# A change to a kernel

A Trainium2 kernel in raw Bass. Each change is traced through the code before it is run; then its result is given, and at the end why.

## The inputs

The reference program's inputs, by name, type and shape:

~~~text
x: float32 [32, 112, 256]
ctx_1024: float32 [32, 375, 256]
g_xattn: float32 [1]
g_ffn: float32 [1]
L0_xattn_Wq: float32 [256, 256]
L0_xattn_bq: float32 [256]
L0_xattn_Wk: float32 [256, 256]
L0_xattn_bk: float32 [256]
L0_xattn_Wv: float32 [256, 256]
L0_xattn_bv: float32 [256]
L0_xattn_Wo: float32 [256, 256]
L0_xattn_bo: float32 [256]
L0_ffn_Wq: float32 [256, 256]
L0_ffn_bq: float32 [256]
L0_ffn_Wk: float32 [256, 256]
L0_ffn_bk: float32 [256]
L0_ffn_Wv: float32 [256, 256]
L0_ffn_bv: float32 [256]
L0_ffn_Wo: float32 [256, 256]
L0_ffn_bo: float32 [256]
L0_ffn_gW: float32 [256, 8]
L0_ffn_gb: float32 [8]
L0_ffn_W1: float32 [8, 256, 512]
L0_ffn_b1: float32 [8, 512]
L0_ffn_W2: float32 [8, 512, 256]
L0_ffn_b2: float32 [8, 256]
L0_ffn_ln1_g: float32 [256]
L0_ffn_ln1_b: float32 [256]
L0_ffn_ln2_g: float32 [256]
L0_ffn_ln2_b: float32 [256]
~~~

## The kernel

This version passes the check below. Parts that the changes do not touch are left out, as marked.

~~~python
import concourse.bass as bass
from concourse import mybir
from contextlib import ExitStack
F32 = mybir.dt.float32
I32 = mybir.dt.int32
U32 = mybir.dt.uint32
BF16 = mybir.dt.bfloat16
ALU = mybir.AluOpType
ACT = mybir.ActivationFunctionType
AX_X = mybir.AxisListType.X
NB, T, D = 32, 112, 256
S = 375
H, HD = 16, 16
P = 128
# ... lines 15 to 24 left out
DMA = 16
E = 8
F = 512
FC = F // P
TOP = 2
ROWS = 32
RT = P // ROWS
RH = ROWS // HD
U = DC * RH
QUAD = RT * U * T
SENT, AT_GATE, AT_BACK = D + 2, D, D + 1
# ... lines 36 to 43 stand in the diff
def index_of(step):
    return int(step[len(kind_of(step)):] or 0)
class Plan:
    def __init__(self, items, peeled, body, lag, order, pools):
# ... lines 48 to 61 left out
class Written(Plan):
    def __init__(self, items, lag, order, pools, begin, end, first, last, once=""):
# ... lines 64 to 67 left out
        for s in first:
            self.add(s, done)
        for b in range(begin, end):
            for s, ahead in order:
                assert b - lag[s[0]] + ahead == done[s]
                self.add(s, done)
        for s in last:
            self.add(s, done)
        assert all(n == (1 if s[0] in once else items) for s, n in done.items())
        self.starts = {}
        for use in self.program:
# ... lines 79 to 83 left out
    def add(self, step, done):
# ... lines 85 to 89 left out
class Turn:
    def __init__(self, plan, base, p=None, only=None):
        self.plan, self.base, self.p, self.only = plan, base, p, only
# ... lines 93 to 98 left out
    def item(self, stage, times=1, plus=0):
        const = (self.base - self.plan.lag[stage]) * times + plus
        return const if self.p is None else self.p * (self.plan.body * times) + const
    def later(self, stage, lag):
        return self.base - self.plan.lag[stage] >= lag
# ... lines 104 to 108 left out
    def count(self, step, plus=1):
# ... lines 110 to 119 left out
DEEP = {"A": 3, "C": 2}
# ... lines 121 to 139 left out
LAST = """
# ... lines 141 to 156 left out
    E.out B.s2 M.mT F.load B.pv1 C.v C.yT E.norm B.s0 A.v1 E.gate E.out F.res B.pv2 X.max C.qk0 E.pick F.oN E.rank
    B.s1 B.pv0 C.v F.aT F.shift B.s2 X.mT F.out E.norm B.pv1 E.copy F.norm E.send D.s B.pv2 C.qk1 D.pv C.bias C.yT
    E.gate F.oN E.oN X.max E.aT F.aT E.pick F.res C.qk0 X.mT F.out F.load E.copy E.out D.s E.rank C.bias E.norm
    F.norm C.qk1 C.v D.pv E.oN X.max C.yT E.aT E.gate F.shift E.send C.qk0 C.bias X.mT E.out E.norm E.send D.s C.qk1
    E.pick E.rank D.pv E.gate E.oN E.pick E.copy E.copy E.rank X.max E.aT X.mT E.out E.send D.s E.norm C.v D.pv
    E.gate E.oN E.pick E.aT E.rank F.shift E.copy E.out E.copy E.norm E.send E.gate E.pick E.rank E.send""".split()
BEGIN, END = 8, 26
ATTENTION = Written(
    NB, {"S": 1, "W": 2, "N": 0, "A": 1, "M": 1, "B": 2, "F": 3, "C": 4, "X": 5, "D": 5, "E": 6},
    ORDER,
    {"bank": (3, {"A.k", "A.v", "A.xT", "A.q", "M.mT", "F.oN", "F.aT", "F.out", "C.yT", "C.qk", "C.v",
                  "X.mT", "W.gate", "W.fold", "E.oN", "E.aT", "E.out", "E.rank", "D.pv"}),
# ... lines 169 to 171 left out
TR = 6
EXPERTS = Plan(NT, 9, TR, {"A": 0, "B": 1, "D": 2}, ["A.x", "B.hT", "D.y"], {})
JT = NB * T // P
JR = 4
JOIN = Plan(JT, 8, JR, {"A": 0, "B": 1}, ["A.add", "B.norm"], {})
X1_PARTS = 4
assert JT % X1_PARTS == 0
def build(nc, io):
    ctx = ExitStack()
    with ctx:
        def sb(name, shape, dt=F32):
            return ctx.enter_context(nc.sbuf_tensor(name, shape, dt))
        def sem(name):
            return ctx.enter_context(nc.semaphore(name))
        ident = sb("ident", [P, P])
# ... lines 187 to 191 left out
        tile_no = sb("tile_no", [P, 1], I32)
# ... lines 193 to 202 left out
        gates = sb("gates", [P, 2])
        tanh_g = sb("tanh_g", [P, 2])
        gate_w = sb("gate_w", [P, DC, E])
        gate_b = sb("gate_b", [P, E])
# ... lines 207 to 213 stand in the diff
        below = sb("below", [P, P], BF16)
        ones = sb("ones", [P, P], BF16)
        count_up = sb("count_up", [P, E], I32)
        expert_ids = sb("expert_ids", [P, E])
        region_of = sb("region_of", [P, E])
# ... lines 219 to 225 stand in the diff
        turned_w, ones_w = hidden_w[:, 0, 0:DC * D].rearrange("p (c n) -> p c n", n=D), hidden_w[:, 1, 0:P]
        rows_bank, hidden_bank, output_bank = [banks[0], sums], [banks[1], banks[2]], [quad[:, i, :] for i in range(2)]
        join_bank = [banks[0], banks[1], banks[2], sums]
        scope = ExitStack()
        def sb(name, shape, dt=F32):
            return scope.enter_context(nc.sbuf_tensor(name, shape, dt))
# ... lines 232 to 258 left out
        xm = sb("xm", [T, 2, TOP, SENT])
# ... lines 260 to 267 left out
        top_exp = sb("top_exp", [T, TOP])
        top_ids = sb("top_ids", [T, TOP])
        top_expert = sb("top_expert", [T, 8], U32)
        chosen = sb("chosen", [T, TOP, E])
        chosen_any = sb("chosen_any", [T, E], BF16)
        rows_here = sb("rows_here", [T, E])
        rows_pick = sb("rows_pick", [T, TOP, E])
        route = sb("route", [T, TOP])
        send_row = sb("send_row", [T, 2, TOP], U32)
# ... lines 277 to 279 left out
        counts = sb("counts", [P, E])
        tiles_i = sb("tiles_i", [P, E], I32)
        tiles = sb("tiles", [P, E])
        tiles_end = sb("tiles_end", [P, E])
        ones_f = sb("ones_f", [P, E])
        tile_f = sb("tile_f", [P, 1])
        past = sb("past", [P, E])
        count_step = sb("count_step", [P, E])
# ... lines 288 to 293 stand in the diff
        tile_w = sb("tile_w", [P, 2, DC, F])
# ... lines 295 to 301 stand in the diff
        join_stats = sb("join_stats", [P, 2, 6])
        join_moments = sb("join_moments", [P, JR, 2])
        join_inv = sb("join_inv", [P, JR, 1])
# ... lines 305 to 313 left out
        sent = [sem(f"sent{i}") for i in range(2)]
        moe_loaded = sem("moe_loaded")
        output_b_loaded = sem("output_b_loaded")
# ... lines 317 to 327 stand in the diff
        table_ready = sem("table_ready")
        tile_loaded = [sem(f"tile_loaded{i}") for i in range(TR)]
        out_stored = [sem(f"out_stored{i}") for i in range(2)]
# ... lines 331 to 346 left out
        vset = sem("vset")
# ... lines 348 to 351 left out
        rows_zeroed = sem("rows_zeroed")
        consts = sem("consts")
# ... lines 354 to 365 left out
        RINGS_SET = 2 * (DEEP["A"] + DEEP["C"])
# ... lines 367 to 391 left out
        def attention_over(eng):
            for k in range(2):
                eng.wait_ge(sent[k], NB // 2 * DMA * TOP)
                eng.wait_ge(x1_stored[k], NB // 2 * DMA)
        def keys_over(eng):
            eng.wait_ge(made["A.k"], NB * DC)
            eng.wait_ge(made["A.v"], NB * 2)
            eng.wait_ge(made["B.s"], NB * ATTENTION.repeats["B.s"])
        def experts_over(eng):
            for k in range(2):
                eng.wait_ge(out_stored[k], (NT + 1 - k) // 2 * DMA)
        block = ctx.enter_context(nc.Block())
        @block.sync
        def _(sp):
            def square(w, a):
                return sp.dma_start(w[:, :, :], a.rearrange("(c p) n -> p c n", p=P))
            def column(b, a):
                return sp.dma_start(b[:, :], a.rearrange("(c p) -> p c", p=P), allow_slow_non_contiguous=True)
            def row(b, a):
                return sp.dma_start(b[:, :], a.partition_broadcast(P))
            def load_output_w(half):
                for e in range(E):
                    sp.dma_start(output_w[half][:, :, e * D:(e + 1) * D],
                                 io["output_w"][e, half * F // 2:(half + 1) * F // 2, :].rearrange("(c p) d -> p c d", p=P)
                                 ).then_inc(output_w_loaded, DMA)
            def move(t):
                for step in t.steps():
                    s = step[0]
                    if step == "N.load":
                        n, k = t.item("N"), t.slot("N")
                        if t.later("N", 2):
                            sp.wait_ge(normed["N"], t.item("N", 1, -1))
                        sp.dma_start(x_in[:, k, :], io["x"][bass.ds(n * T, T), :]).then_inc(x_loaded[k], DMA)
                        if t.later("N", 2):
                            sp.wait_ge(made["A.k"], t.item("N", 2, -2))
                            sp.wait_ge(made["A.v"], t.item("N", 2, -2))
                        sp.dma_start(ctxT[:, k, :, :], io["ctxT"][bass.ds(n * P, P), :, :]).then_inc(ctx_loaded[k], DMA)
                    elif step == "F.load":
                        n, k = t.item("F"), t.slot("F")
                        if t.later("F", 2):
                            sp.wait_ge(taken["F.out"], t.item("F", 1, -1))
                        sp.dma_start(x_res[:, k, :], io["x"][bass.ds(n * T, T), :]).then_inc(res_loaded[k], DMA)
                    elif step == f"B.pv{NSC - 1}" and t.p is None and t.item("B") == NB - 1:
# ... lines 435 to 448 stand in the diff
                        sp.dma_start(kept_rows(n, AT_X1), x1_shift[:, k, :]).then_inc(x1_stored[k], DMA)
            def load_weights(stage):
                if stage == "K":
                    square(wxk, io["wxk"]).then_inc(w_loaded["K"], DMA)
                    column(bxk, io["bxk"]).then_inc(w_loaded["K"], DMA)
                if stage == "Q":
                    square(wxq, io["wxq"]).then_inc(w_loaded["Q"], DMA)
                    column(bxq, io["bxq"]).then_inc(w_loaded["Q"], DMA)
                if stage == "V":
                    square(wxv, io["wxv"]).then_inc(w_loaded["V"], DMA)
                if stage == "B":
                    square(wxo, io["wxo"]).then_inc(w_loaded["B"], DMA)
                    column(bxv, io["bxv"]).then_inc(w_loaded["B"], DMA)
                    row(bxo, io["bxo"]).then_inc(w_loaded["B"], DMA)
                    sp.dma_start(gates[:, 0:1], io["g_xattn"].partition_broadcast(P)).then_inc(w_loaded["B"], DMA)
                    sp.dma_start(gates[:, 1:2], io["g_ffn"].partition_broadcast(P)).then_inc(w_loaded["B"], DMA)
                if stage == "C":
                    for w, a in ((wso, "wso"), (wsq, "wsq"), (wsk, "wsk"), (wsv, "wsv")):
                        sp.dma_start(w[:, :, 0:D], io[a].rearrange("(c p) n -> p c n", p=P)).then_inc(w_loaded["C"], DMA)
                    for b, a in ((bsq, "bsq"), (bsk, "bsk"), (bsv, "bsv"), (bso_column, "bso"), (ln1_g_column, "ln1_g"),
                                 (ln1_b_column, "ln1_b")):
                        column(b, io[a]).then_inc(w_loaded["C"], DMA)
                    for b, a in ((bso, "bso"), (gate_b, "gate_b"), (ln1_g, "ln1_g"), (ln1_b, "ln1_b"),
                                 (ln2_g, "ln2_g"), (ln2_b, "ln2_b")):
                        row(b, io[a]).then_inc(w_loaded["C"], DMA)
                    sp.dma_start(gate_w[:, :, :], io["gate_w"].rearrange("(c p) e -> p c e", p=P)).then_inc(w_loaded["C"], DMA)
            def turn(t):
                move(t)
                n = t.item("N")
                if t.only != "N.load":
# ... lines 479 to 484 stand in the diff
                    for e in range(2 * (n - 6), 2 * (n - 6) + 2):
                        sp.dma_start(hidden_w[:, :, e * F:(e + 1) * F],
                                     io["hidden_w"][e].rearrange("(c p) f -> p c f", p=P)).then_inc(moe_loaded, DMA)
                        sp.dma_start(hidden_b[:, :, e:e + 1], io["hidden_b"][e].rearrange("(c p one) -> p c one", p=P, one=1),
                                     allow_slow_non_contiguous=True).then_inc(moe_loaded, DMA)
                if 6 + E // 2 <= n < 6 + E:
                    for e in range(2 * (n - 6) - E, 2 * (n - 6) - E + 2):
# ... lines 492 to 497 stand in the diff
                if t.active("A"):
                    n, k = t.item("A"), t.slot("A", TR)
                    first = sp.value_load(table[0:1, bass.ds(n + NT, 1)], min_val=0, max_val=E * REGION - P)
                    if t.later("A", TR):
                        sp.wait_ge(tile_done, t.item("A", 1, 1 - TR))
                    sp.dma_start(tile_in[:, k, :], io["sent"][bass.ds(first, P), :]).then_inc(tile_loaded[k], DMA)
            EXPERTS.run(sp, expert_turn)
            experts_over(sp)
            def join_turn(t):
                if t.active("A"):
                    n, k = t.item("A"), t.slot("A", JR)
                    if t.later("A", JR):
                        sp.wait_ge(join_added, t.item("A", 1, 1 - JR))
                    sp.dma_start(join_in[:, k, :, :], kept[bass.ds(n * P, P), 0:TOP, :]).then_inc(join_loaded[k], DMA)
            JOIN.run(sp, join_turn)
        @block.gpsimd
        def _(pool):
            pool.memset(ident[:, :], 0.0).then_inc(zeroed, 1)
            pool.memset(below[:, :], 1.0).then_inc(zeroed, 1)
            pool.memset(ones[:, :], 1.0).then_inc(zeroed, 1)
            pool.memset(mask[:, :], 0.0).then_inc(zeroed, 1)
            pool.memset(minus_ones[:, :], -1.0).then_inc(consts, 1)
            pool.memset(minus_half[:, :], -0.5).then_inc(consts, 1)
            pool.wait_ge(zeroed, 4)
            pool.wait_ge(consts, 2)
            for i in range(RT):
                pool.memset(mask[i * ROWS:i * ROWS + HD, 0:1], 1.0).then_inc(masked, 1)
            pool.wait_ge(masked, RT)
            pool.affine_select(out=ident[:, :], in_=ident[:, :], compare_op=ALU.not_equal, fill=1.0, base=0,
                               pattern=[[-1, P]], channel_multiplier=1).then_inc(consts, 1)
            pool.affine_select(out=below[:, :], in_=below[:, :], compare_op=ALU.is_gt, fill=0.0, base=0,
# ... lines 529 to 535 stand in the diff
                               pattern=[[-1, U], [-ROWS, RT]], channel_multiplier=1).then_inc(rows_zeroed, 1)
# ... lines 537 to 542 stand in the diff
                    if s == "E":
                        pool.wait_ge(gained, t.item(s, 2))
                        pool.wait_ge(logits_made, t.item(s))
                    else:
# ... lines 547 to 549 left out
            def turn(t):
                for step in t.steps():
# ... lines 552 to 555 left out
                    elif step == "F.res":
# ... lines 557 to 560 left out
                        pool.tensor_tensor(x_res[:, k, :], x_res[:, k, :], bxo[0:T, :], ALU.add).then_inc(res_shifted, 1)
                    elif step == "F.shift":
# ... lines 563 to 568 left out
                        pool.tensor_tensor(x1_shift[:, k, :], x1[:, k, :], ln2_shift[0:T, :], ALU.add).then_inc(shifted, 1)
                    elif step == "C.bias":
# ... lines 571 to 576 left out
                        pool.tensor_tensor(y_bias[:, t.slot("C", 3), :], y[:, k, :], bso[0:T, :],
                                           ALU.add).then_inc(y_biased, 1)
                    elif step == "E.send":
                        n, k = t.item("E"), t.slot("E")
# ... lines 581 to 588 stand in the diff
                    elif step == "F.norm":
                        invert(t, "F")
            ATTENTION.run(pool, turn)
# ... lines 592 to 598 stand in the diff
                        ap=take_back[:, k, :], axis=0), in_=tile_out[:, k, :], in_offset=None).then_inc(out_stored[k], DMA)
            EXPERTS.run(pool, expert_turn)
            def join_turn(t):
                if t.active("B"):
# ... lines 603 to 610 left out
        def _(act):
            act.wait_ge(consts, 2)
# ... lines 613 to 630 left out
            def turn(t):
# ... lines 632 to 637 left out
                for step in t.steps():
# ... lines 639 to 652 left out
                    elif kind == "A.v":
                        if t.item("A") == 0:
                            act.wait_ge(vset, RINGS_SET)
# ... lines 656 to 687 left out
                    elif step == "E.copy":
                        act.wait_ge(gained, t.item("E", 2, 2))
                        if t.later("E", 2):
                            act.wait_ge(sent[k], t.dmas("E", 0, TOP))
                        act.activation(xm[:, k, 1, 0:D], xm[:, k, 0, 0:D], ACT.Copy).then_inc(xm_copied, 1)
                    elif step == "E.gate":
# ... lines 694 to 698 left out
                        act.activation(top_exp[:, :], top_logits[:, 0:TOP], ACT.Exp, bias=minus_max[:, :]).then_inc(gates_exped, 1)
# ... lines 700 to 724 left out
            for k in range(2):
                act.wait_ge(x1_stored[k], NB // 2 * DMA)
            def expert_turn(t):
                if t.active("A"):
                    n, k = t.item("A"), t.slot("A")
                    e = act.value_load(table[0:1, bass.ds(n, 1)], min_val=0, max_val=E - 1)
# ... lines 731 to 733 left out
                    act.activation(tile_inT[:, k, :, :].rearrange("p c t -> p (c t)"), rows_bank[k][:, 0:D],
                                   ACT.Copy).then_inc(ex_taken["A.x"], 1)
                    act.activation(tile_w[:, k, :, :], hidden_w[:, :, bass.ds(e * F, F)], ACT.Copy).then_inc(weights_moved, 1)
                if 2 <= t.base < 2 + X1_PARTS and t.p is None:
                    n = JT // X1_PARTS
                    act.dma_start(x1_in[:, (t.base - 2) * n * D:(t.base - 1) * n * D].rearrange("p (n d) -> p n d", d=D),
                                  kept[(t.base - 2) * n * P:(t.base - 1) * n * P, AT_X1, :].rearrange("(n p) d -> p n d", p=P)
                                  ).then_inc(x1_loaded, DMA)
            EXPERTS.run(act, expert_turn)
            def join_turn(t):
                if t.active("B"):
                    n, k = t.item("B"), t.slot("B", JR)
                    act.wait_ge(result_steps, t.item("B", 2, 2))
                    act.dma_start(io["out"][bass.ds(n * P, P), :], result[:, k, :]).then_inc(result_stored[k], DMA)
# ... lines 748 to 751 left out
        def _(dve):
            def prepare():
                dve.memset(values["A"][:, DEEP["A"] - 1, :, :, :], 0.0).then_inc(vset, 1)
                for k in range(DEEP["C"]):
                    dve.memset(values["C"][:, k, :, :, :], 0.0).then_inc(vset, 1)
                dve.wait_ge(vset, DEEP["A"] + DEEP["C"])
                for a in "AC":
                    for k in range(DEEP[a]):
                        dve.memset(values[a][:, k, :, :, HD:HD + 1], 1.0).then_inc(vset, 1)
                dve.wait_ge(vset, RINGS_SET)
# ... lines 762 to 776 stand in the diff
                        dve.wait_ge(gained, t.item(s, 2))
                        dve.wait_ge(logits_made, t.item(s))
                    else:
                        dve.wait_ge(normed[s], t.item(s))
# ... lines 781 to 785 left out
                dve.tensor_scalar(moments[s][:, 1:2], moments[s][:, 1:2], EPS, None, ALU.add).then_inc(measured[s], 1)
            def normalize(t, s, src, dst):
                dve.wait_ge(inverted[s], t.item(s, 1, 1))
                dve.tensor_scalar(dst, src, moments[s][:, 0:1], inv_std[s][:, :], ALU.subtract,
                                  ALU.mult).then_inc(normed[s], 1)
            def average(t, s):
# ... lines 792 to 796 left out
                dve.reciprocal(inv_sum[s][:, :].unsqueeze(2), heads[:, :, HD:HD + 1]).then_inc(inv_sums[s], 1)
                dve.wait_ge(inv_sums[s], t.item(s, 1, 1))
                dve.tensor_tensor(att[s][:, :].rearrange("t (h w) -> t h w", w=HD), heads[:, :, 0:HD],
                                  inv_sum[s][:, :].unsqueeze(2).to_broadcast([T, H, HD]),
                                  ALU.mult).then_inc(taken[step], 1)
            def turn(t):
                for step in t.steps():
                    s, kind = step[0], kind_of(step)
                    k, bank = t.slot(s), bank_of(t, step)
                    if step == "S.mask":
                        dve.wait_ge(masked, RT)
                        dve.tensor_scalar(mask[:, 1:2], mask[:, 0:1], -1.0, 1.0, ALU.mult, ALU.add).then_inc(masked, 1)
                        dve.wait_ge(masked, RT + 1)
                        weights(dve, "Q")
                        for e in range(RH):
                            dve.tensor_scalar(bxqm[:, :, e:e + 1], bxq[:, :].unsqueeze(2), mask[:, e:e + 1], None,
                                              ALU.mult).then_inc(masked, 1)
                    elif step == "S.set":
                        prepare()
                    elif step == "W.gate0":
# ... lines 817 to 819 left out
                        for out, w, b in ((gained_w, gate_w[:, :, :], ln1_g_column), (gate_parts[:, 0, :, :], gate_w[:, :, :], ln1_b_column),
                                          (gate_parts[:, 1, :, :], gained_w, bso_column)):
                            dve.tensor_tensor(out, w, b[:, :].unsqueeze(2).to_broadcast([P, DC, E]), ALU.mult).then_inc(gate_made, 1)
# ... lines 823 to 825 left out
                    elif step == "W.gate1":
                        dve.wait_ge(made["W.gate"], 2)
                        dve.tensor_scalar(minus_gain[:, :], bank[:, 2 * E:3 * E], -1.0, None, ALU.mult).then_inc(gate_made, 1)
                        dve.tensor_tensor(gate_shift[:, :], bank[:, 3 * E:4 * E], gate_b[:, :], ALU.add).then_inc(gate_made, 1)
# ... lines 830 to 832 left out
                    elif step == "W.gate2":
                        dve.wait_ge(made["W.gate"], 3)
                        dve.tensor_tensor(out_gate[:, :], bank[:, 0:E], out_gate[:, :], ALU.add).then_inc(taken["W.gate"], 1)
                        dve.wait_ge(taken["W.gate"], 3)
                    elif step == "W.fold":
                        weights(dve, "B", "C")
                        for e in range(RH):
                            dve.tensor_scalar(bsqm[:, :, e:e + 1], bsq[:, :].unsqueeze(2), mask[:, e:e + 1], None,
                                              ALU.mult).then_inc(masked, 1)
                        for columns, b in ((bxv_columns, bxv), (bsv_columns, bsv)):
                            dve.tensor_copy(columns[:, :, :], b[:, :].unsqueeze(2).to_broadcast([P, DC, P])).then_inc(columns_set, 1)
                        dve.wait_ge(tanh_done, 2)
                        for out, a in ((ln2_gain, ln2_g), (ln2_shift, ln2_b)):
                            dve.tensor_scalar(out[:, :], a[:, :], tanh_g[:, 1:2], None, ALU.mult).then_inc(vset, 1)
                        dve.wait_ge(made["W.fold"], 1)
# ... lines 848 to 854 stand in the diff
                        if t.later("N", 1):
                            dve.wait_ge(made["A.xT"], t.item("N"))
                        measure(t, "N", x_in[:, k, :])
                        normalize(t, "N", x_in[:, k, :], x_norm[:, :])
                    elif step == "C.v":
# ... lines 860 to 864 left out
                        dve.tensor_tensor(y_gate[:, t.slot("C", 3), :], bank[0:T, D:D + E], out_gate[0:T, :], ALU.add)
# ... lines 866 to 887 left out
                    elif kind in ("M.mT", "X.mT"):
# ... lines 889 to 891 left out
                        dve.tensor_tensor(maxT[a][:, slot_of(t, s), :, :], bank[:, 0:T].unsqueeze(1).to_broadcast([P, U, T]),
                                          place[:, :].unsqueeze(2).to_broadcast([P, U, T]), ALU.mult).then_inc(taken[kind], 1)
                    elif kind in ("F.oN", "E.oN"):
                        average(t, s)
                    elif step == "E.gate":
# ... lines 897 to 905 left out
                        dve.tensor_scalar(minus_max[:, :], top_logits[:, 0:1], -1.0, None, ALU.mult).then_inc(gate_steps, 1)
                        dve.wait_ge(gate_steps, t.item("E", GATE_STEPS, 3))
                        if t.later("E", 1):
                            dve.wait_ge(made["E.rank"], t.item("E"))
                            dve.wait_ge(row_steps, t.item("E", 6))
                        dve.tensor_copy(top_ids[:, :], top_expert[:, 0:TOP]).then_inc(gate_steps, 1)
                        dve.wait_ge(gate_steps, t.item("E", GATE_STEPS, 4))
                        dve.tensor_tensor(chosen[:, :, :], expert_ids[0:T, :].unsqueeze(1).to_broadcast([T, TOP, E]),
                                          top_ids[:, :].unsqueeze(2).to_broadcast([T, TOP, E]), ALU.is_equal).then_inc(gate_steps, 1)
                        dve.wait_ge(gate_steps, t.item("E", GATE_STEPS, 5))
                        dve.tensor_tensor(chosen_any[:, :], chosen[:, 0, :], chosen[:, 1, :], ALU.add).then_inc(gate_steps, 1)
                    elif step == "E.pick":
# ... lines 918 to 920 left out
                        if t.later("E", 2):
                            dve.wait_ge(sent[k], t.dmas("E", 0, TOP))
                        dve.tensor_scalar(xm[:, k, :, AT_GATE:AT_GATE + 1], top_exp[:, :].unsqueeze(2), gate_inv[:, :], float(TOP),
                                          ALU.mult, ALU.mult).then_inc(row_steps, 1)
                        if t.later("E", 1):
                            dve.wait_ge(back_moved, t.item("E"))
                        dve.tensor_copy(xm[:, k, :, AT_BACK:AT_BACK + 1], back_row[:, :].unsqueeze(2)).then_inc(row_steps, 1)
                        dve.wait_ge(row_steps, t.item("E", 6, 2))
                        dve.tensor_scalar(back_row[:, :], back_row[:, :], float(KEPT * T), None, ALU.add).then_inc(back_moved, 1)
                    elif step == "E.rank":
                        dve.wait_ge(made["E.rank"], t.count(step))
                        dve.tensor_tensor(rows_here[:, :], bank[0:T, 0:E], next_row[0:T, :], ALU.add).then_inc(row_steps, 1)
                        dve.wait_ge(row_steps, t.item("E", 6, 3))
                        dve.tensor_tensor(next_row[:, :], bank[:, E:2 * E], next_row[:, :], ALU.add).then_inc(taken["E.rank"], 1)
                        dve.wait_ge(taken["E.rank"], t.count(step))
                        dve.tensor_tensor(rows_pick[:, :, :], chosen[:, :, :], rows_here[:, :].unsqueeze(1)
                                          .to_broadcast([T, TOP, E]), ALU.mult).then_inc(row_steps, 1)
                        dve.wait_ge(row_steps, t.item("E", 6, 4))
# ... lines 939 to 946 stand in the diff
                        if t.later("F", 2):
                            dve.wait_ge(normed["F"], t.item("F", 1, -1))
                            dve.wait_ge(shifted, t.item("F", 1, -1))
                        dve.scalar_tensor_tensor(x1[:, k, :], bank[0:T, 0:D], tanh_g[0:T, 0:1], x_res[:, k, :],
                                                 ALU.mult, ALU.add).then_inc(taken["F.out"], 1)
# ... lines 952 to 958 left out
                    elif step == "E.out":
# ... lines 960 to 965 left out
                        dve.tensor_tensor(row_gate[:, t.slot("E"), :], bank[0:T, D:D + E], y_gate[:, t.slot("E", 3), :], ALU.add).then_inc(row_gated, 1)
                        dve.tensor_tensor(r[:, :], bank[0:T, 0:D], y_bias[:, t.slot("E", 3), :], ALU.add).then_inc(taken["E.out"], 1)
                        dve.wait_ge(taken["E.out"], t.count(step))
                        measure(t, "E", r[:, :])
                    elif step == "E.norm":
                        if t.later("E", 1):
                            dve.wait_ge(gained, t.item("E", 2))
                        dve.scalar_tensor_tensor(r_gain[:, :], r[:, :], moments["E"][:, 0:1], ln1_g[0:T, :],
                                                 ALU.subtract, ALU.mult).then_inc(gained, 1)
# ... lines 975 to 977 left out
                        dve.scalar_tensor_tensor(centred[:, :], minus_gain[0:T, :], moments["E"][:, 0:1], row_gate[:, t.slot("E"), :],
                                                 ALU.mult, ALU.add).then_inc(row_centred, 1)
# ... lines 980 to 984 left out
                        dve.scalar_tensor_tensor(logits[:, t.slot("E"), :], centred[:, :], inv_std["E"][:, :], gate_shift[0:T, :],
                                                 ALU.mult, ALU.add).then_inc(logits_made, 1)
                        dve.wait_ge(gained, t.item("E", 2, 1))
                        if t.later("E", 2):
                            dve.wait_ge(sent[k], t.dmas("E", 0, TOP))
                            dve.wait_ge(xm_copied, t.item("E", 1, -1))
                        dve.scalar_tensor_tensor(xm[:, k, 0, 0:D], r_gain[:, :], inv_std["E"][:, :], ln1_b[0:T, :],
                                                 ALU.mult, ALU.add).then_inc(gained, 1)
            for i in range(DEEP["A"] - 1):
                dve.memset(values["A"][:, i, :, :, :], 0.0).then_inc(vset, 1)
            ATTENTION.run(dve, turn)
            keys_over(dve)
            def step(*waits):
                dve.wait_ge(plan_steps, *waits)
            dve.tensor_tensor(counts[:, :], next_row[:, :], region_of[:, :], ALU.subtract).then_inc(plan_steps, 1)
            dve.memset(ones_f[:, :], 1.0).then_inc(plan_steps, 1)
            dve.tensor_copy(tile_f[:, :], tile_no[:, :]).then_inc(plan_steps, 1)
            step(3)
            dve.tensor_scalar(tiles_i[:, :], counts[:, :], float(P - 1), None, ALU.add).then_inc(plan_steps, 1)
            step(4)
            dve.tensor_scalar(tiles_i[:, :], tiles_i[:, :], P.bit_length() - 1, None, ALU.arith_shift_right).then_inc(plan_steps, 1)
            step(5)
            dve.tensor_copy(tiles[:, :], tiles_i[:, :]).then_inc(plan_steps, 1)
            step(6)
            dve.tensor_tensor_scan(tiles_end[:, :], ones_f[:, :], tiles[:, :], 0.0, ALU.mult, ALU.add).then_inc(plan_steps, 1)
            step(7)
            dve.tensor_scalar(past[:, :], tiles_end[:, :], tile_f[:, :], None, ALU.is_le).then_inc(plan_steps, 1)
            dve.tensor_tensor(count_step[:, 0:E - 1], counts[:, 1:E], counts[:, 0:E - 1], ALU.subtract).then_inc(plan_steps, 1)
            step(9)
            for i, (w, out) in enumerate(((ones_f, tile_expert), (tiles, tile_base), (count_step, tile_count))):
                dve.tensor_tensor_reduce(junk[:, i, 0:E - 1], past[:, 0:E - 1], w[:, 0:E - 1], 1.0, 0.0, ALU.mult, ALU.add,
# ... lines 1016 to 1030 stand in the diff
            def expert_turn(t):
                if t.active("B"):
                    n, k = t.item("B"), t.slot("B")
                    e = dve.value_load(table[0:1, bass.ds(n, 1)], min_val=0, max_val=E - 1)
# ... lines 1035 to 1037 left out
                    for f in range(FC):
                        ins = dve.tensor_scalar(hiddenT[:, k, f, :], hidden_bank[k][:, f * P:(f + 1) * P],
                                                hidden_b[:, f, bass.ds(e, 1)], 0.0, ALU.add, ALU.max)
                    ins.then_inc(ex_taken["B.hT"], 1)
                if t.active("D"):
                    n, k = t.item("D"), t.slot("D")
                    e = dve.value_load(table[0:1, bass.ds(n, 1)], min_val=0, max_val=E - 1)
                    tile, meta = tile_in[:, t.slot("D", TR), 0:D], tile_in[:, t.slot("D", TR), D:SENT]
                    dve.wait_ge(ex_made["D.y"], t.item("D", 1, 1))
# ... lines 1047 to 1060 stand in the diff
                    dve.scalar_tensor_tensor(tile_out[:, k, :], tile_sum[:, k, :], meta[:, 0:1], tile, ALU.mult, ALU.add).then_inc(tile_done, 1)
            EXPERTS.run(dve, expert_turn)
            dve.wait_ge(x1_loaded, X1_PARTS * DMA)
            def join_turn(t):
# ... lines 1065 to 1071 left out
                if b:
                    if t.later("B", 1):
                        dve.wait_ge(result_steps, t.item("B", 2))
                    dve.scalar_tensor_tensor(join_gain[:, :], join_bank[kB][:, 0:D], join_moments[:, kB, 0:1], ln2_gain[:, :],
                                             ALU.subtract, ALU.mult).then_inc(result_steps, 1)
                if a:
# ... lines 1078 to 1083 left out
                    dve.tensor_scalar(join_moments[:, kA, 1:2], join_moments[:, kA, 1:2], TOP * TOP * EPS, None, ALU.add).then_inc(join_steady, 1)
                if b:
# ... lines 1086 to 1089 left out
                    dve.scalar_tensor_tensor(result[:, kB, :], join_gain[:, :], join_inv[:, kB, :], x1_in[:, bass.ds(t.item("B", D), D)],
                                             ALU.mult, ALU.add).then_inc(result_steps, 1)
            JOIN.run(dve, join_turn)
        @block.tensor
        def _(pe):
            def transpose_cols(t, step, src, rows, n):
                bank = bank_of(t, step)
                for c in range(n):
                    mm = pe.transpose(bank[:, c * rows:(c + 1) * rows], src[:, c * P:(c + 1) * P],
                                      ident[0:rows, 0:rows])
# ... lines 1100 to 1133 left out
            def turn(t):
                for step in t.steps():
# ... lines 1136 to 1208 left out
                    elif kind in ("M.mT", "X.mT"):
# ... lines 1210 to 1212 left out
                        pe.transpose(bank[:, 0:T], row_max[stack_of[s]][:, :], ident[0:T, 0:T]).then_inc(made[kind], 1)
# ... lines 1214 to 1228 left out
                    elif kind in ("F.oN", "E.oN"):
                        pe.wait_ge(taken["B.pv" if s == "F" else "D.pv"], t.item(s, 1, 1))
                        for g in range(NG):
                            mm = pe.transpose(bank[0:T, g * P:(g + 1) * P], outT[s][:, g * T:(g + 1) * T], ident[:, :])
# ... lines 1233 to 1245 left out
                    elif step == "E.rank":
                        pe.wait_ge(gate_steps, t.item("E", GATE_STEPS, 6))
                        pe.matmul(bank[0:T, 0:E], below[0:T, 0:T], chosen_any[:, :], start=True, stop=True)
                        pe.matmul(bank[:, E:2 * E], ones[0:T, :], chosen_any[:, :], start=True, stop=True,
# ... lines 1250 to 1258 left out
                    elif step == "C.v":
                        pe.wait_ge(taken["C.yT"], t.item("C", 1, 1))
                        if t.item("C") == 0:
                            pe.wait_ge(taken["W.gate"], 3)
                        for c in range(DC):
                            mm = pe.matmul(bank[0:T, 0:D + E], yT[:, c, :], wsv[:, c, :], start=c == 0, stop=c == DC - 1)
# ... lines 1265 to 1273 stand in the diff
                if t.active("A"):
                    k, kin = t.slot("A"), t.slot("A", TR)
                    pe.wait_ge(tile_loaded[kin], t.dmas("A", depth=TR))
                    if t.later("A", 2):
                        pe.wait_ge(ex_taken["A.x"], t.item("A", 1, -1))
                    for c in range(DC):
                        mm = pe.transpose(rows_bank[k][:, c * P:(c + 1) * P], tile_in[:, kin, c * P:(c + 1) * P], ident[:, :])
                    mm.then_inc(ex_made["A.x"], 1)
                if t.active("B"):
                    k = t.slot("B")
# ... lines 1284 to 1292 left out
                if t.base == EXPERTS.lag["D"]:
                    pe.wait_ge(output_w_loaded, E * DMA)
                if t.active("D"):
                    n, k = t.item("D"), t.slot("D")
                    e = pe.value_load(table[0:1, bass.ds(n, 1)], min_val=0, max_val=E - 1)
# ... lines 1298 to 1300 left out
                    for f in range(FC):
                        mm = pe.matmul(output_bank[k][:, 0:D], hiddenT[:, k, f, :],
                                       output_w[:, f, bass.ds(e * D, D)],
# ... lines 1304 to 1306 left out
            def join_turn(t):
                if t.active("A"):
# ... lines 1309 to 1312 left out
                    for i in range(TOP):
                        mm = pe.matmul(join_bank[k][:, 0:D], ident[:, :], join_in[:, k, i, :], start=i == 0, stop=i == TOP - 1)
# ... lines 1315 to 1319 left out
def kernel(**inputs):
# ... lines 1321 to 1323 left out
    arrays = {"x": np.asarray(inputs["x"]).reshape(NB * T, D), "ctxT": np.asarray(inputs["ctx_1024"]).reshape(NB, S, DC, P).transpose(0, 3, 2, 1).reshape(NB * P, DC, S)}
# ... lines 1325 to 1332 left out
    io, feed = {}, {}
    for name, a in arrays.items():
        feed[f"in_{name}_dram"] = np.ascontiguousarray(a)
        io[name] = nc.dram_tensor(f"in_{name}_dram", a.shape, F32, kind="ExternalInput").ap()
    io["out"] = nc.dram_tensor("out_dram", (NB * T, D), F32, kind="ExternalOutput").ap()
    for name, rows, columns in (("kept", SPILL + NT * P, D), ("sent", E * REGION, SENT)):
        io[name] = nc.dram_tensor(f"{name}_dram", (rows, columns), F32).ap()
# ... lines 1340 to 1342 left out
~~~

## The check

Each version is built for the chip and then run in the instruction-level simulator with its race detector on. The run must end, and the outputs must be finite and agree with the reference within bounds. A version can fail by a data race, a semaphore race, a deadlock, NaN or inf, wrong values, a read of memory that it has not written, or a refusal by the build. The simulator fills memory that was never written with NaN and refuses most reads of bytes that still belong to an earlier tile.

## Change 1, to the kernel above

~~~diff
--- before.py
+++ after.py
@@ -36,8 +36,6 @@
 KEPT, AT_X1 = TOP + 1, TOP
 SPILL = NB * T * KEPT
 REGION = NB * T + P
-LAST_KNOWN = NB - 3
-BEHIND = (NB - 1 - LAST_KNOWN) * T + P
 NT = NB * T * TOP // P + E - 1
 def kind_of(step):
     return step.rstrip("0123456789")
@@ -207,7 +205,6 @@
         gate_parts = sb("gate_parts", [P, 2, DC, E])
         minus_gain, gate_shift, out_gate = (sb(n, [P, E]) for n in ("minus_gain", "gate_shift", "out_gate"))
         zero_row = sb("zero_row", [P, SENT // 2])
-        next_i = sb("next_i", [P, E], I32)
         hidden_w = sb("hidden_w", [P, DC, E * F])
         hidden_b = sb("hidden_b", [P, FC, E])
         output_w = sb("output_w", [P, FC, E * D])
@@ -219,7 +216,7 @@
         next_row = sb("next_row", [P, E])
         back_row = sb("back_row", [T, TOP])
         back_i = sb("back_i", [T, TOP], I32)
-        spill_row = sb("spill_row", [P, 1])
+        spill_rows = sb("spill_rows", [P, NT], I32)
         banks = [ctx.enter_context(nc.psum_tensor(f"bank{i}", [P, BANK], F32)) for i in range(3)]
         quad = ctx.enter_context(nc.psum_tensor("quad", [P, RT, BANK], F32))
         sums = ctx.enter_context(nc.psum_tensor("sums", [P, BANK], F32))
@@ -288,6 +285,9 @@
         junk = sb("junk", [P, 3, E])
         tile_expert, tile_base, tile_count = (sb(n, [P, 1]) for n in ("tile_expert", "tile_base", "tile_count"))
         tile_row, tile_rest = sb("tile_row", [P, 1]), sb("tile_rest", [P, 1])
+        tile_want, tile_twice = sb("tile_want", [P, 1]), sb("tile_twice", [P, 1])
+        twice_diag = sb("twice_diag", [P, NT], BF16)
+        row_is_new, spill_to = sb("row_is_new", [P, NT]), sb("spill_to", [P, NT])
         table = sb("table", [1, 2 * NT], I32)
         tile_in = sb("tile_in", [P, TR, SENT])
         tile_inT = sb("tile_inT", [P, 2, DC, P])
@@ -295,7 +295,6 @@
         hiddenT = sb("hiddenT", [P, 2, FC, P])
         tile_sum = sb("tile_sum", [P, 2, D])
         tile_out = sb("tile_out", [P, 2, D])
-        is_spill = sb("is_spill", [P, 1])
         take_back = sb("take_back", [P, 2, 1], U32)
         join_in = sb("join_in", [P, JR, TOP, D])
         x1_in = sb("x1_in", [P, JT * D])
@@ -317,11 +316,11 @@
         output_w_loaded = sem("output_w_loaded")
         plan_steps = sem("plan_steps")
         gate_made, row_gated, row_centred, logits_made = (sem(n) for n in ("gate_made", "row_gated", "row_centred", "logits_made"))
-        rows_known = sem("rows_known")
-        tails_zeroed = sem("tails_zeroed")
+        margins_zeroed = sem("margins_zeroed")
         xm_copied = sem("xm_copied")
         back_moved = sem("back_moved")
-        spill_steps = sem("spill_steps")
+        taken_back = sem("taken_back")
+        twice_known, twice_spread, spill_known = sem("twice_known"), sem("twice_spread"), sem("spill_known")
         tile_done = sem("tile_done")
         table_turned = sem("table_turned")
         weights_moved = sem("weights_moved")
@@ -435,14 +434,6 @@
                         keys_over(sp)
                         sp.dma_start(output_b[:, :], io["output_b"].rearrange("e d -> (e d)").partition_broadcast(P)
                                      ).then_inc(output_b_loaded, DMA)
-                    elif step == "E.rank" and t.item("E") == LAST_KNOWN:
-                        sp.wait_ge(rows_zeroed, 5)
-                        sp.wait_ge(rows_known, 1)
-                        for e in range(E):
-                            row_no = sp.value_load(next_i[0:1, e:e + 1], min_val=e * REGION, max_val=e * REGION + (LAST_KNOWN + 1) * T)
-                            sp.dma_start(io["sent"][bass.ds(row_no, BEHIND), :].rearrange("(p r) (h d) -> p (r h) d", r=4, h=2),
-                                         zero_row[0:BEHIND // 4, :].unsqueeze(1).to_broadcast([BEHIND // 4, 8, SENT // 2])
-                                         ).then_inc(tails_zeroed, DMA)
                     elif step == "F.shift":
                         n, k = t.item("F"), t.slot("F")
                         sp.wait_ge(shifted, t.item("F", 1, 1))
@@ -479,6 +470,11 @@
                     return
                 for stage in ("KQV", "BC")[n] if n < 2 else ():
                     load_weights(stage)
+                if n == 5:
+                    sp.wait_ge(rows_zeroed, 5)
+                    for e in range(E):
+                        sp.dma_start(io["sent"][e * REGION:e * REGION + P, :].rearrange("p (h d) -> p h d", h=2),
+                                     zero_row[:, :].unsqueeze(1).to_broadcast([P, 2, SENT // 2])).then_inc(margins_zeroed, DMA)
                 if n == 6:
                     sp.wait_ge(taken["W.gate"], 3)
                 if 6 <= n < 6 + E // 2:
@@ -492,6 +488,7 @@
                         sp.dma_start(output_w[:, :, e * D:(e + 1) * D], io["output_w"][e].rearrange("(c p) d -> p c d", p=P)
                                      ).then_inc(output_w_loaded, DMA)
             ATTENTION.run(sp, turn)
+            sp.wait_ge(margins_zeroed, E * DMA)
             attention_over(sp)
             sp.wait_ge(table_ready, 1)
             def expert_turn(t):
@@ -529,7 +526,7 @@
                                pattern=[[1, P]], channel_multiplier=-1).then_inc(consts, 1)
             pool.iota(count_up[:, :], pattern=[[1, E]], base=0, channel_multiplier=0).then_inc(consts, 1)
             pool.iota(tile_no[:, :], pattern=[[0, 1]], base=0, channel_multiplier=1).then_inc(consts, 1)
-            pool.iota(back_i[:, :], pattern=[[1, TOP]], base=1, channel_multiplier=KEPT).then_inc(consts, 1)
+            pool.iota(back_i[:, :], pattern=[[1, TOP]], base=0, channel_multiplier=KEPT).then_inc(consts, 1)
             pool.memset(place_of[:, :, :], 0.0).then_inc(rows_zeroed, 1)
             pool.wait_ge(rows_zeroed, 1)
             pool.affine_select(out=place_of[:, :, :], in_=place_of[:, :, :], compare_op=ALU.not_equal, fill=1.0, base=0,
@@ -537,6 +534,7 @@
             for a in "AC":
                 pool.memset(row_max[a][:, :], 0.0).then_inc(rows_zeroed, 1)
             pool.memset(zero_row[:, :], 0.0).then_inc(rows_zeroed, 1)
+            pool.iota(spill_rows[:, :], pattern=[[P, NT]], base=SPILL, channel_multiplier=1).then_inc(rows_zeroed, 1)
             def invert(t, s):
                 pool.wait_ge(measured[s], t.item(s, 3, 3))
                 if t.later(s, 1):
@@ -581,8 +579,6 @@
                         pool.wait_ge(xm_copied, t.item("E", 1, 1))
                         pool.wait_ge(row_steps, t.item("E", 6, 6))
                         settled(pool, passed_pool)
-                        if t.item("E") > LAST_KNOWN:
-                            pool.wait_ge(tails_zeroed, E * DMA)
                         for i in range(TOP):
                             pool.indirect_dma_start(out=io["sent"], out_offset=bass.IndirectOffsetOnAxis(
                                 ap=send_row[:, k, i:i + 1], axis=0), in_=xm[:, k, i, :], in_offset=None).then_inc(sent[k], DMA)
@@ -592,7 +588,7 @@
             def expert_turn(t):
                 if t.active("D"):
                     k = t.slot("D")
-                    pool.wait_ge(spill_steps, t.item("D", 3, 3))
+                    pool.wait_ge(taken_back, t.item("D", 1, 1))
                     pool.wait_ge(tile_done, t.item("D", 1, 1))
                     settled(pool, passed_pool)
                     pool.indirect_dma_start(out=io["kept"], out_offset=bass.IndirectOffsetOnAxis(
@@ -762,15 +758,14 @@
                 dve.wait_ge(consts, 7)
                 dve.tensor_copy(expert_ids[:, :], count_up[:, :]).then_inc(vset, 1)
                 dve.wait_ge(vset, RINGS_SET + 1)
-                dve.tensor_scalar(region_of[:, :], expert_ids[:, :], float(REGION), None, ALU.mult).then_inc(vset, 1)
+                dve.tensor_scalar(region_of[:, :], expert_ids[:, :], float(REGION), float(P), ALU.mult, ALU.add).then_inc(vset, 1)
                 dve.wait_ge(vset, RINGS_SET + 2)
                 dve.tensor_copy(next_row[:, :], region_of[:, :]).then_inc(vset, 1)
                 dve.tensor_copy(back_row[:, :], back_i[:, :]).then_inc(vset, 1)
-                dve.tensor_scalar(spill_row[:, :], tile_no[:, :], float(SPILL + 1), None, ALU.add).then_inc(vset, 1)
-                dve.wait_ge(vset, RINGS_SET + 5)
+                dve.wait_ge(vset, RINGS_SET + 4)
                 dve.wait_ge(rows_zeroed, 4)
                 dve.tensor_reduce(place[:, :], place_of[:, :, :], AX_X, ALU.add).then_inc(vset, 1)
-                dve.wait_ge(vset, RINGS_SET + 6)
+                dve.wait_ge(vset, RINGS_SET + 5)
             def measure(t, s, src):
                 if t.later(s, 1):
                     if s == "E":
@@ -848,7 +843,7 @@
                         for i, b in enumerate((bxo, bso)):
                             dve.tensor_tensor(b[:, :], bank[:, i * D:(i + 1) * D], b[:, :], ALU.add).then_inc(biases_set, 1)
                         dve.wait_ge(biases_set, 2)
-                        dve.wait_ge(vset, RINGS_SET + 8)
+                        dve.wait_ge(vset, RINGS_SET + 7)
                         dve.tensor_scalar(bxo[:, :], bxo[:, :], tanh_g[:, 0:1], None, ALU.mult).then_inc(taken["W.fold"], 1)
                     elif step == "N.ln":
                         dve.wait_ge(x_loaded[k], t.dmas("N"))
@@ -939,8 +934,6 @@
                         dve.tensor_reduce(route[:, 0:TOP], rows_pick[:, :, :], AX_X, ALU.add).then_inc(row_steps, 1)
                         dve.wait_ge(row_steps, t.item("E", 6, 5))
                         dve.tensor_copy(send_row[:, k, :], route[:, 0:TOP]).then_inc(row_steps, 1)
-                        if t.item("E") == LAST_KNOWN:
-                            dve.tensor_copy(next_i[:, :], next_row[:, :]).then_inc(rows_known, 1)
                     elif step == "F.out":
                         dve.wait_ge(made["F.out"], t.count(step))
                         dve.wait_ge(res_shifted, t.item("F", 1, 1))
@@ -1016,15 +1009,27 @@
                                          out[:, :]).then_inc(plan_steps, 1)
             step(12)
             dve.tensor_tensor(tile_row[:, :], tile_f[:, :], tile_base[:, :], ALU.subtract).then_inc(plan_steps, 1)
-            dve.tensor_tensor(tile_rest[:, :], tile_count[:, :], counts[:, 0:1], ALU.add).then_inc(plan_steps, 1)
+            dve.scalar_tensor_tensor(tile_rest[:, :], tile_count[:, :], float(-P), counts[:, 0:1], ALU.add, ALU.add).then_inc(plan_steps, 1)
             step(14)
+            dve.tensor_scalar(tile_want[:, :], tile_row[:, :], float(P), None, ALU.mult).then_inc(plan_steps, 1)
             dve.scalar_tensor_tensor(tile_row[:, :], tile_row[:, :], float(P), tile_rest[:, :], ALU.mult,
                                      ALU.min).then_inc(plan_steps, 1)
-            step(15)
+            step(16)
+            dve.tensor_tensor(tile_twice[:, :], tile_want[:, :], tile_row[:, :], ALU.subtract).then_inc(plan_steps, 1)
+            step(17)
             dve.scalar_tensor_tensor(tile_row[:, :], tile_expert[:, :], float(REGION), tile_row[:, :], ALU.mult,
                                      ALU.add).then_inc(plan_steps, 1)
+            step(18)
+            dve.tensor_scalar(tile_row[:, :], tile_row[:, :], float(P), None, ALU.add).then_inc(plan_steps, 1)
             dve.wait_ge(table_turned, 1)
             dve.tensor_copy(table[:, :], rows_bank[0][0:1, 0:2 * NT]).then_inc(table_ready, 1)
+            dve.tensor_scalar(twice_diag[:, :], ident[:, 0:NT], tile_twice[:, :], float(P), ALU.mult, ALU.min).then_inc(twice_known, 1)
+            dve.wait_ge(twice_spread, 1)
+            dve.tensor_scalar(row_is_new[:, :], rows_bank[1][:, 0:NT], tile_f[:, :], None, ALU.is_le).then_inc(spill_known, 1)
+            dve.wait_ge(spill_known, 1)
+            dve.wait_ge(rows_zeroed, 6)
+            dve.scalar_tensor_tensor(spill_to[:, :], row_is_new[:, :], 1.0, spill_rows[:, :], ALU.is_lt, ALU.mult).then_inc(spill_known, 1)
+            dve.wait_ge(spill_known, 2)
             dve.wait_ge(output_b_loaded, DMA)
             dve.wait_ge(moe_loaded, 2 * E * DMA)
             dve.wait_ge(table_ready, 1)
@@ -1047,14 +1052,8 @@
                     if t.later("D", 2):
                         dve.wait_ge(tile_done, t.item("D", 1, -1))
                         dve.wait_ge(out_stored[k], t.dmas("D", 0))
-                    if t.later("D", 1):
-                        dve.wait_ge(spill_steps, t.item("D", 3))
-                    dve.tensor_scalar(is_spill[:, :], meta[:, 1:2], 0.0, spill_row[:, :], ALU.is_equal,
-                                      ALU.mult).then_inc(spill_steps, 1)
-                    dve.wait_ge(spill_steps, t.item("D", 3, 1))
-                    dve.tensor_scalar(spill_row[:, :], spill_row[:, :], float(P), None, ALU.add).then_inc(spill_steps, 1)
-                    dve.scalar_tensor_tensor(take_back[:, k, :], meta[:, 1:2], -1.0, is_spill[:, :], ALU.add,
-                                             ALU.add).then_inc(spill_steps, 1)
+                    dve.scalar_tensor_tensor(take_back[:, k, :], meta[:, 1:2], row_is_new[:, bass.ds(n, 1)], spill_to[:, bass.ds(n, 1)],
+                                             ALU.mult, ALU.add).then_inc(taken_back, 1)
                     dve.tensor_tensor(tile_sum[:, k, :], output_bank[k][:, 0:D], output_b[:, bass.ds(e * D, D)],
                                       ALU.add).then_inc(ex_taken["D.y"], 1)
                     dve.wait_ge(ex_taken["D.y"], t.item("D", 1, 1))
@@ -1265,9 +1264,11 @@
                         mm.then_inc(made[kind], 1)
             pe.wait_ge(consts, 7)
             ATTENTION.run(pe, turn)
-            pe.wait_ge(plan_steps, 16)
+            pe.wait_ge(plan_steps, 19)
             pe.transpose(rows_bank[0][0:1, 0:NT], tile_expert[0:NT, :], ident[0:NT, 0:NT])
             pe.transpose(rows_bank[0][0:1, NT:2 * NT], tile_row[0:NT, :], ident[0:NT, 0:NT]).then_inc(table_turned, 1)
+            pe.wait_ge(twice_known, 1)
+            pe.matmul(rows_bank[1][:, 0:NT], ones[0:NT, :], twice_diag[0:NT, :], start=True, stop=True).then_inc(twice_spread, 1)
             pe.wait_ge(moe_loaded, 2 * E * DMA)
             pe.wait_ge(table_ready, 1)
             def expert_turn(t):
~~~

### Trace

1. Hunks in order.
- `LAST_KNOWN`, `BEHIND`, `next_i`, `is_spill` removed; `spill_row` [P,1] becomes `spill_rows` [P,NT] I32.
- New tiles: `tile_want`, `tile_twice`, `twice_diag` (BF16), `row_is_new`, `spill_to`.
- Semaphores `rows_known`, `tails_zeroed`, `spill_steps` out; `margins_zeroed`, `taken_back`, `twice_known`, `twice_spread`, `spill_known` in.
- SP: tail zeroing removed; at n == 5, P rows at each region's head zeroed; wait on `margins_zeroed` after attention.
- Pool: `back_i` base 1 to 0; iota of `spill_rows` (`rows_zeroed`); `tails_zeroed` wait dropped; scatter waits on `taken_back`.
- DVE: `region_of` gains +P; `vset` counts drop by one; `next_i` copy dropped; plan steps 16 to 19; `take_back` in one instruction.
- PE: waits on 19; new matmul into `rows_bank[1]` = `sums`.

2. Constants. NB·T = 3584, REGION = 3712, NT = 56+7 = 63, SPILL = 10752, SENT = 258. `kept` has SPILL + 8064 rows.

3. `vset`. After `RINGS_SET` come `expert_ids` (+1), `region_of` (+2), `next_row` and `back_row` (+4), `place` (+5), and two ln2 ops in W.fold (+7). The waits at +4, +5 and +7 match.

4. `rows_zeroed`, all on Pool: memset 1, `affine_select` 2, two `row_max` 3 and 4, `zero_row` 5, the iota 6. SP waits on 5 and DVE on 4 and 6. Can the sixth increment stand in for the fifth? All come from one engine, which the Trainium skill, "PSUM — Partial Sum Buffer", calls strict FIFO. The wait on 4 already had a later unwaited increment, so the sixth adds no new shape of wait. The wait on 6 needs all increments.

5. Margin DMA. The destination [128, 2, 129] is fed from `zero_row` [128,129], broadcast on the source side. Each destination element is named once. Eight DMAs give 128, which is the wait `E * DMA`. `n == 5` lies below `BEGIN` = 8; the early return for "N.load" is partly left out, but the neighbouring `n == 6` test sits on the same path. Do margins collide with the E.send scatter, now without its wait? `next_row` starts at e·3712+128, and the last row possible is e·3712+128+3583 = e·3712+3711. The two row sets are disjoint and stay inside the region. Readers are the SP tile loads, after `margins_zeroed` and `attention_over(sp)`.

6. Tile rows. Let j = tile − base and c = the expert's count, still `next_row − region_of`. Then want = 128j, row = min(128j, c−128), twice = want − row, first = e·3712 + row + 128.
- c = 300: j=0 gives row 0; j=1 gives 128; j=2 gives min(256,172) = 172, twice 84, rows 172..299, all written.
- c = 50: row −78, first = e·3712+50, rows 50..127 in the margin and 128..177 real, twice 78.
- Unused tiles: `past` over 0:E−1 maps them to expert 7 with row c−128 and twice ≥ 128, clamped by `min(…, P)` to 128.
- Bounds: first is at most 7·3712+3584 = 29568 = `E*REGION − P`, and at least e·3712.
No unwritten row of `sent` is read.

7. `plan_steps`. 13 and 14, step(14). `tile_want` (15) reads `tile_row`, and the next instruction (16) overwrites `tile_row` in place with no wait between them. That is a write after a read on one FIFO engine. The same pair occurs at 17 (`tile_twice` reads `tile_row`) and 18, closed by `step(17)`; that wait suggests care for such hazards, but 15 to 16 has none. On the engine, instruction 16 starts after 15 has streamed its input. The warning in the Trainium skill, "VectorE: DVE Perf Modes", concerns read-after-write only. The printed code guards same-engine write-after-read elsewhere: `dve.wait_ge(row_steps, t.item("E", 6, 2))` stands before `back_row` is advanced after its copy, and the removed `dve.wait_ge(spill_steps, t.item("D", 3, 1))` stood before `spill_row` advanced. No semaphore orders 15's read against 16's write, so this is an open race candidate.

8. Test of step 7 against the remaining code. In E.rank, `rows_here` reads `next_row`, and `dve.wait_ge(row_steps, t.item("E", 6, 3))` precedes its in-place update. Every printed case of read followed by overwrite on DVE carries a wait, while 15 to 16 is the one new pair that does not. The pair runs once on every schedule. `step(16)` comes after both and orders nothing between them.

9. Later plan steps. 18, `step(18)`, 19; PE waits on 19 for `tile_row`. `twice_diag` reads `tile_twice`, covered by `step(17)`, and `ident`, covered by `consts` 7. Values 0..128 are exact in bf16. On partitions ≥ 63 the values are finite and multiplied by 0.

10. New matmul. `ones[0:63,:]` bf16 × `twice_diag[0:63,:]` bf16 into `sums[:,0:63]` fp32, start=True. Both operands are legal, and entry [p,n] = twice[n]. Is `sums` still in use by attention? Its attention users are left out. The matmul follows all of PE's attention work, and `twice_known` follows all of DVE's turns. An ACT read of `sums` is covered by PE's wait on `taken["B.pv"]` in F.oN; the DVE plan follows the last E.rank, which follows D.pv and the gate. The `table` copy reads `banks[0]`, a different bank.

11. Reuse of `sums`. DVE reads `rows_bank[1]` for `row_is_new`. PE's next write there is the expert A transpose for item 1 (k=1). PE waits on `moe_loaded`, `table_ready` and `tile_loaded[1]`. `table_ready` fires before `twice_known`, so it says nothing about the `row_is_new` read. `ex_taken["A.x"]` is waited only from item 2. With lag B = 1, turn 1 issues A(1) before B(0), so no DVE increment has yet been waited on. SP's load of tile 1 also depends only on `table_ready`. Nothing printed orders DVE's read of `sums` (`spill_known` 1) before PE's transpose into `sums[:,0:256]`; `spill_known` is waited only by DVE. This is a cross-engine write after a read on one PSUM bank. The Trainium skill, "PSUM — Partial Sum Buffer", also names such an overlap a collision. The PE expert turn's A branch is printed in full and has no closing wait.

12. Scatter values. `take_back` = back·new + spill_to. A new row goes to its back row (base 0, 3t+i, advancing by 336). A repeated or margin row goes to SPILL+128n+p, at most SPILL+8063, in bounds and unique. `is_le` gives twice ≤ p. `spill_to` is ordered by `spill_known` 2. The wait on `taken_back` for n+1 matches one increment per item, and slot reuse is closed by `out_stored[k]`.

13. Space. Growth is under 1 KiB per partition and one semaphore net.

14. Weighing. Counts, indices and values hold, with no deadlock or unwritten read. Two unordered pairs remain. The first met is step 7's `tile_row` read and overwrite. The stronger is step 11's DVE read of `sums` against PE's transpose of tile 1, unordered on every schedule. The forecast is a data race.

Verdict before the run: it fails with a data race (chance of passing: 7 in 100).

### Result

The version failed with a data race.

~~~text
PsumBankConflict: PSUM bank conflict (core 0): PE WRITE(sums) and the earlier DVE READ(sums) both use PSUM bank 7, partitions 0-31, and nothing orders them: the earlier instruction is DVE instruction #1694 and engine PE is only synchronized with DVE instructions through #1693.
Prior Instruction I-9144 : DVE TensorScalarPtr wait:S[twice_spread]>=1 out=[dt.float32@row_is_new_set:[[63, 128], [1, 63]]] in=[dt.float32@sums_set:[[512, 128], [1, 63]], dt.float32@tile_f_set:[[1, 128], [1, 1]]] op0=AluOpType.is_le reverse0=False op1=AluOpType.bypass reverse1=False apply_transpose=False is_tensor_scalar_addr=False is_scalar_tensor_tensor=False is_tensor_tensor_scan=False negate_second_output=False  update:S[spill_known]++1
Current Instruction I-19037 :  PE Matmult wait:S[tile_loaded1]>=16 out=[dt.float32@sums_set:[[512, 128], [1, 128]]] in=[dt.float32@ident_set:[[128, 128], [1, 128]], dt.float32@tile_in_set+258:[[1548, 128], [1, 128]]] start_tensor_calc=True stop_tensor_calc=True is_transpose=True tile_size=(128, 128) tile_position=(0, 0) 
~~~

## Trying a fix

Step 11 found it: DVE's `row_is_new` read of `sums` (I-9144, bank 7) increments `spill_known`, but PE's tile 1 transpose (I-19037) waits only on `tile_loaded1`. PE needs that increment before its expert turns; a wait ahead of `EXPERTS` covers every later write.

~~~diff
--- before.py
+++ after.py
@@ -1270,4 +1270,5 @@
             pe.wait_ge(twice_known, 1)
             pe.matmul(rows_bank[1][:, 0:NT], ones[0:NT, :], twice_diag[0:NT, :], start=True, stop=True).then_inc(twice_spread, 1)
+            pe.wait_ge(spill_known, 1)
             pe.wait_ge(moe_loaded, 2 * E * DMA)
             pe.wait_ge(table_ready, 1)
~~~

The first `spill_known` increment is the completion of the `sums` read, so PE's later transposes follow it. DVE itself waits for that increment before the second one, so the uncounted increment cannot race with PE's wait. DVE needs only `twice_spread`, which PE issues beforehand, so no cycle arises. No memory or semaphore is added. The remaining risk is a fault hidden later, in the expert or join turns, such as wrong scatter rows; the arithmetic of steps 6 and 12 speaks against it. Chance of passing: 88 in 100.

The patched version passed the check.

The run confirms the added wait for the simulator; the patched version was not run on a chip. The patch cures the fault. "DVE needs only `twice_spread`" is too narrow: `dve.wait_ge(table_turned, 1)` also precedes the read, though PE issues that increment earlier too, so no cycle arises. The wait also holds tile 0's transpose, which writes `banks[0]`; in front of tile 1's transpose would also do.

## Why change 1 failed

The rule comes from the Trainium skill, "PSUM — Partial Sum Buffer": two engines' accesses to one bank × quadrant need a semaphore between them. In the earlier kernel the plan's only printed PSUM read was the `table` copy from `rows_bank[0]`, covered by `pe.wait_ge(table_ready, 1)`.

A chip is exposed too: an overlap raises `PSUM_COLLISION`, and an early transpose overwrites columns 0..62 before `row_is_new` is formed.

The trace in hindsight. Step 11 decided it and named the reported pair.
- Step 11, "no DVE increment has yet been waited on": PE has waited on `plan_steps`, `table_ready` and `twice_known`, all incremented before the read.
- Step 11, "depends only on `table_ready`": SP also waits on `margins_zeroed` and in `attention_over(sp)` before that load; neither orders it after the read.
- Step 13, "one semaphore net": three out, five in, net two.
- Step 14, "The first met is step 7's": the message reports `sums`. The patched version keeps the `tile_want`/`tile_row` pair of steps 7 and 8 without a wait, so the checker accepts it; on a chip it is not run.

Step 5's early return is itself printed, as the first line of its hunk; which turns carry `only` is left out, as are attention's users of `sums` in step 10. The patched version keeps both and the checker raises neither.

To carry over. When a change borrows a PSUM bank between phases and adds a read from another engine, find every other engine's next access to that bank and quadrant and check that it is ordered after that read, for example by a wait on the read's own increment or on that of a later compute instruction or drain of the reading engine. A wait on an earlier instruction of the reading engine does not cover it.
